# A change to a kernel

A Trainium2 kernel in raw Bass. Each change is traced through the code before it is run; then its result is given, and at the end why.

## The inputs

From the reference program:

~~~python
kernel_name = 'mk_gps_d1_gnn_r8_6ba634'
~~~

The reference program's inputs, by name, type and shape:

~~~text
x: float32 [6250, 256]
src: int32 [200000]
dst: int32 [200000]
L0_gnn_W_l: float32 [256, 256]
L0_gnn_b_l: float32 [256]
L0_gnn_W_r: float32 [256, 256]
L0_gnn_W_ln: float32 [256, 256]
L0_mix_w_qkv: float32 [256, 768]
L0_mix_b_qkv: float32 [768]
L0_mix_kln_g: float32 [32]
L0_mix_kln_b: float32 [32]
L0_mix_vln_g: float32 [32]
L0_mix_vln_b: float32 [32]
L0_mix_w1: float32 [256, 256]
L0_mix_b1: float32 [256]
L0_mix_w2: float32 [256, 256]
L0_mix_b2: float32 [256]
L0_ffn_Wr: float32 [256, 8]
L0_ffn_W1s: float32 [256, 1024]
L0_ffn_b1s: float32 [1024]
L0_ffn_W2s: float32 [1024, 256]
L0_ffn_b2s: float32 [256]
L0_ffn_W1p: float32 [8, 256, 1024]
L0_ffn_b1p: float32 [8, 1024]
L0_ffn_W2p: float32 [8, 1024, 256]
L0_ffn_b2p: float32 [8, 256]
~~~

## The kernel

This version passes the check below. Parts that the changes do not touch are left out, as marked.

~~~python
import concourse.bass as bass
from concourse import mybir
from contextlib import ExitStack
F32 = mybir.dt.float32
I32 = mybir.dt.int32
U32 = mybir.dt.uint32
ALU = mybir.AluOpType
ACT = mybir.ActivationFunctionType
AX = mybir.AxisListType.X
RMAX = bass.bass_isa.ReduceOp.max
IND = bass.IndirectOffsetOnAxis
ds = bass.ds
P = 128
NODES, D = 6250, 256
EDGES = 200000
NT = -(-NODES // P)
NP = NT * P
KD = D // P
U = 8
NG = -(-EDGES // (P * U))
HEADS, HC = 8, 32
NH2 = 2 * HEADS
F = 1024
KF = F // P
E, TOPK = 8, 2
STEPS = NT * TOPK + E
PADROWS = NP + P
SLOTS = (E - 1) * NP + (STEPS - NT) * P
EPS = 1e-5
XCH = 7
RW = D + 2
class Own:
    def __init__(self, eng, sem, ready):
        self.eng, self.sem, self.ready = eng, sem, ready
        self.done = eng.alloc_register("own_done")
        eng.reg_mov(self.done, 0)
    def step(self, ins, constant_wait=False):
        ins.then_inc(self.sem, 1)
        self.eng.reg_add(self.done, self.done, 1)
        if constant_wait:
            self.eng.wait_ge(*self.ready)
        self.eng.wait_ge(self.sem, self.done)
def gps_layer(nc, x, idx, dst, wl, bl, wr, wln, wkv, bkv, wq, bq, kvg, kvb, w1, b1, w2, b2, wrt,
# ... lines 44 to 46 left out
    with ctx:
        def sb(name, shape, dt=F32):
            return ctx.enter_context(nc.sbuf_tensor(name, shape, dt))
        def pb(name, shape):
            return ctx.enter_context(nc.psum_tensor(name, shape, F32))
        def sem(name):
            return ctx.enter_context(nc.semaphore(name))
        xn_d = nc.dram_tensor("xn_d", [NP, D], F32, kind="Internal").ap()
        xf_d = nc.dram_tensor("xf_d", [PADROWS, D], F32, kind="Internal").ap()
        slot_d = nc.dram_tensor("slot_d", [SLOTS, 2], I32, kind="Internal").ap()
# ... lines 57 to 69 left out
        tabf_s = sb("tabf_s", [1, 5, P])
# ... lines 71 to 90 left out
        x_s = region[:, 0:NT * D].rearrange("p (t d) -> p t d", d=D)
        w2p_s = region[:, :].rearrange("p (e j d) -> p e j d", e=E, d=D)
        late = sb("late", [P, NT * RW])
        agg_s = late[:, :].rearrange("p (t d) -> p t d", d=RW)
        dst_s = sb("dst_s", [P, NG * U], I32)
        idx_s = [sb(f"idx_s{h}", [P, U], I32) for h in range(2)]
        ring = [sb(f"ring{h}", [P, U, RW]) for h in range(2)]
        onehot = sb("onehot", [P, U, P])
        tile_i = sb("tile_i", [1, 2 * NG], I32)
        ext_s = onehot[:, 0:4, :].rearrange("p a b -> p (a b)")[:, 0:2 * NG]
        extr_s = onehot[:, 4:8, :].rearrange("p a b -> p (a b)")[:, 0:2 * NG]
        span_s = sb("span_s", [1, 2 * NG], I32)
        w1p_s = [late[:, h * KD * F:(h + 1) * KD * F].rearrange("p (k f) -> p k f", f=F) for h in range(2)]
        b2p_s, xg_s, yg_s = ([late[:, 2 * KD * F + (2 * i + h) * D:][:, 0:D] for h in range(2)] for i in range(3))
        slot_s = [sb(f"slot_s{h}", [P, 2], I32) for h in range(2)]
        b1p_s = [sb(f"b1p_s{h}", [P, KF]) for h in range(2)]
        work = sb("work", [P, 4, 2 * D])
        cen_s, sq_s, kvn_s, kvh_s = (work[:, i, :] for i in range(4))
        hid_s = work[:, 0:2, :].rearrange("p a (b c) -> p (a b) c", c=P)
        t1_s, t2_s, t3_s, t4_s = (work[:, 2 + i // 2, i % 2 * D:(i % 2 + 1) * D] for i in range(4))
        xt_s = sb("xt_s", [P, 4, P])
        xft_s = sb("xft_s", [P, KD, P])
        act_s = sb("act_s", [P, 4, P])
        xnr_s = sb("xnr_s", [P, D])
        mean_s = sb("mean_s", [P, D])
        st_s = sb("st_s", [P, XCH, 6])
        mv_s = sb("mv_s", [P, XCH, 2])
        ve_s = sb("ve_s", [P, NH2])
        sd_s = sb("sd_s", [P, NH2])
# ... lines 120 to 125 left out
        ohp_s = sb("ohp_s", [P, TOPK, E])
        sel_s = sb("sel_s", [P, E])
        base_s = sb("base_s", [P, E])
        rv_s = sb("rv_s", [P, 16])
        posi_s = sb("posi_s", [P, TOPK], I32)
        pay_s = sb("pay_s", [P, TOPK, 2], I32)
        tabi_s = sb("tabi_s", [1, 2, P], I32)
        nti_s = sb("nti_s", [1, 2, E], I32)
        ntf_s = sb("ntf_s", [1, 4, E])
        p_agg = pb("p_agg", [P, 512])
        p_t = pb("p_t", [P, 4, P])
        p_a = pb("p_a", [P, 4, P])
        p_b = pb("p_b", [P, 2, D])
        p_c = pb("p_c", [P, 2, D])
        p_h = [pb(f"p_h{i}", [P, 4, P]) for i in range(2)]
        p_y = pb("p_y", [P, 2, D])
        p_kv = p_a[:, :, :].rearrange("p a b -> p (a b)")
        names = """wts const xin xn xnst aggz ext extr span own_dve
            idx0 idx1 oneh pass_ added used0 used1
            kvx kvt kvtc proj cen sq ssq ve sd rsr kvh kvs kvm at atc bqk bqc m1p m1 c1p c1
            xr xnr mean tm tc sage mix1 relu g1 gnn mix2 x2 ve2 sd2 xf xfst txf xfc lg h gl y o ost
            mx ex sel cnt pay sc tab w2p
            slot0 slot1 w1p0 w1p1 xg0 xg1 yt ytc yh ygl yy yg0 yg1 scat""".split()
        S = {n: sem(f"s_{n}") for n in names}
        s_row = [[sem(f"s_row{h}_{u}") for u in range(U)] for h in range(2)]
        block = ctx.enter_context(nc.Block())
        def rows(ap, t, n=P):
            return ap[ds(t * n, n), :]
        loads = [(id_s[:, :], ident), (triu_s[:, :], triu), (valid_s[:, :], valid), (iota_s[:, :], iota),
                 (tcol_s[:, :], tcol), (eoff_s[:, :], eoff), (dst_s[:, :], dst), (wl_s[:, :, :], wl),
# ... lines 156 to 160 left out
        WTS = 16 * len(loads)
        @block.sync
        def _(sp):
            for c in range(NT // XCH):
                if c:
                    sp.wait_ge(S["xin"], 16 * c)
                sp.dma_start(x_s[:, c * XCH:(c + 1) * XCH, :],
                             x[c * XCH * P:(c + 1) * XCH * P, :].rearrange("(t p) d -> p t d", p=P)
                             ).then_inc(S["xin"], 16)
                if c == 0:
                    for to, of in loads:
                        sp.dma_start(to, of).then_inc(S["wts"], 16)
            sp.wait_ge(S["const"], 3)
            sp.dma_start(xf_d[NP:PADROWS, :], zero_s[:, :]).then_inc(S["xfst"], 16)
            sp.dma_start(out[NP:NP + P // 2, :], zero_s[0:P // 2, :]).then_inc(S["ost"], 16)
            sp.wait_ge(S["xnst"], 16 * (NT // XCH))
            sp.dma_start(w2p_s, w2p.rearrange("e (j p) d -> p e j d", p=P)).then_inc(S["w2p"], 16)
            def load_idx(it):
                for h in range(2):
                    sp.wait_ge(S[f"used{h}"], it + 1)
                    sp.dma_start(idx_s[h][:, :], idx[ds(2 * it + h, 1), :, :].squeeze(0)
                                 ).then_inc(S[f"idx{h}"], 16)
            with sp.Fori(0, NT) as it:
                sp.wait_ge(S["kvt"], it + 1)
                sp.dma_start(xnr_s[:, :], rows(xn_d, it)).then_inc(S["kvx"], 16)
                load_idx(it)
            with sp.Fori(NT, NG // 2) as it:
                load_idx(it)
            with sp.Fori(0, NT) as p:
                sp.wait_ge(S["x2"], p + 1)
                sp.dma_start(xr_s[:, :], rows(x, p)).then_inc(S["xr"], 16)
                sp.dma_start(xnr_s[:, :], rows(xn_d, p)).then_inc(S["xnr"], 16)
                sp.wait_ge(S["xf"], p + 1)
                sp.dma_start(rows(xf_d, p), xf_s[:, :]).then_inc(S["xfst"], 16)
                sp.wait_ge(S["o"], p + 2)
                sp.dma_start(rows(out, p), o_s[:, :]).then_inc(S["ost"], 16)
            sp.wait_ge(S["tab"], 1)
            sp.wait_ge(S["sc"], 16 * (2 * NT + 1))
            with sp.Fori(0, STEPS // 2) as it:
                for h in range(2):
                    s = 2 * it + h
                    e = sp.value_load(tabi_s[0:1, 0, ds(s, 1)], min_val=0, max_val=E - 1)
                    o = sp.value_load(tabi_s[0:1, 1, ds(s, 1)], min_val=0, max_val=SLOTS - P)
                    sp.wait_ge(S["scat"], 16 * s + 16)
                    sp.dma_start(slot_s[h][:, :], slot_d[ds(o, P), :]).then_inc(S[f"slot{h}"], 16)
                    sp.dma_start(w1p_s[h][:, :, :], w1p[ds(e, 1), :, :].squeeze(0).rearrange("(k p) f -> p k f", p=P)
                                 ).then_inc(S[f"w1p{h}"], 16)
                    sp.dma_start(b1p_s[h][:, :], b1p[ds(e, 1), :, :].squeeze(0)).then_inc(S[f"w1p{h}"], 16)
                    sp.dma_start(b2p_s[h][:, :], b2p[ds(e, 1), :].to_broadcast([P, D])).then_inc(S[f"w1p{h}"], 16)
        @block.gpsimd
        def _(pool):
            nc.gpsimd.memset(ones_s[:, :], 1.0).then_inc(S["const"], 1)
            nc.gpsimd.memset(zero_s[:, :], 0.0).then_inc(S["const"], 1)
            nc.gpsimd.memset(ring[0][:, :, D:RW], 1.0)
            nc.gpsimd.memset(ring[1][:, :, D:RW], 1.0).then_inc(S["const"], 1)
            pool.dma_start(slot_d.rearrange("(p c) w -> p (c w)", p=P), slot0.rearrange("(p c) w -> p (c w)", p=P)
                           ).then_inc(S["sc"], 16)
            pool.wait_ge(S["const"], 3)
            for i in (2, 3):
                pool.dma_start(out[NP + i * P // 4:NP + (i + 1) * P // 4, :], zero_s[0:P // 4, :]
                               ).then_inc(S["scat"], 16)
            pool.wait_ge(S["ext"], 1)
            nc.gpsimd.partition_all_reduce(extr_s[:, :], ext_s[:, :], P, RMAX).then_inc(S["extr"], 1)
# ... lines 224 to 228 left out
            with pool.Fori(0, NG // 2) as it:
                for h in range(2):
                    pool.wait_ge(S["const"], 3)
                    pool.wait_ge(S[f"idx{h}"], turn16)
                    pool.wait_ge(S[f"used{h}"], turn)
                    for u in range(U):
                        pool.indirect_dma_start(
                            out=ring[h][:, u, 0:D], out_offset=None, in_=xn_d,
                            in_offset=IND(ap=idx_s[h][:, u:u + 1], axis=0)).then_inc(s_row[h][u], 16)
                pool.reg_add(turn, turn, 1)
                pool.reg_add(turn16, turn16, 16)
            pool.wait_ge(S["sc"], 16)
            pool.reg_mov(turn, 1)
            with pool.Fori(0, NT) as p:
                pool.wait_ge(S["const"], 3)
                pool.wait_ge(S["pay"], turn)
                for k in range(TOPK):
                    pool.indirect_dma_start(out=slot_d, out_offset=IND(ap=posi_s[:, k:k + 1], axis=0),
                                            in_=pay_s[:, k, :], in_offset=None).then_inc(S["sc"], 16)
                pool.reg_add(turn, turn, 1)
            pool.wait_ge(S["xfst"], 16 * NT + 16)
            pool.wait_ge(S["ost"], 16 * NT + 16)
            pool.reg_mov(turn, 1)
            pool.reg_mov(turn16, 16)
            turn2 = pool.alloc_register("turn2")
            pool.reg_mov(turn2, 2)
            done16 = pool.alloc_register("done16")
            pool.reg_mov(done16, 32)
            with pool.Fori(0, STEPS // 2) as it:
                for h in range(2):
                    pool.wait_ge(S["const"], 3)
                    pool.wait_ge(S[f"slot{h}"], turn16)
                    pool.indirect_dma_start(out=xg_s[h][:, :], out_offset=None, in_=xf_d,
                                            in_offset=IND(ap=slot_s[h][:, 0:1], axis=0)).then_inc(S[f"xg{h}"], 16)
                    pool.wait_ge(S["const"], 3)
                    pool.wait_ge(S[f"yg{h}"], turn if h == 0 else turn2)
                    pool.wait_ge(S["scat"], done16)
                    pool.indirect_dma_start(out=out, out_offset=IND(ap=slot_s[h][:, 0:1], axis=0),
                                            in_=yg_s[h][:, :], in_offset=None, compute_op=ALU.add
                                            ).then_inc(S["scat"], 16)
                    pool.reg_add(done16, done16, 16)
                pool.reg_add(turn, turn, 1)
                pool.reg_add(turn2, turn2, 1)
                pool.reg_add(turn16, turn16, 16)
            pool.wait_ge(S["scat"], 16 * STEPS + 32)
        @block.scalar
        def _(act):
            for n in ("kvtc", "sq"):
                act.sem_inc(S[n], 1)
            with act.Fori(0, NT // XCH) as c:
                act.wait_ge(S["ve"], c + 1)
                nc.scalar.activation(sd_s[:, 0:XCH], ve_s[:, 0:XCH], ACT.Sqrt).then_inc(S["sd"], 1)
                act.wait_ge(S["xn"], c + 1)
                act.dma_start(xn_d[ds(c * (XCH * P), XCH * P), :].rearrange("(t p) d -> p t d", p=P),
                              x_s[:, ds(c * XCH, XCH), :]).then_inc(S["xnst"], 16)
            with act.Fori(0, NT) as it:
                act.wait_ge(S["kvt"], it + 2)
                act.wait_ge(S["proj"], it + 1)
                nc.scalar.activation(xt_s[:, 0:2, :], p_t[:, 0:2, :], ACT.Copy).then_inc(S["kvtc"], 1)
                act.wait_ge(S["cen"], it + 2)
                nc.scalar.activation(sq_s[:, :], cen_s[:, :], ACT.Square).then_inc(S["sq"], 1)
                act.wait_ge(S["ve"], NT // XCH + 1 + it)
                nc.scalar.activation(sd_s[:, :], ve_s[:, :], ACT.Sqrt).then_inc(S["sd"], 1)
            act.wait_ge(S["bqk"], 1)
            nc.scalar.activation(c_s[:, 0:2], p_h[1][:, 0, 0:2], ACT.Copy).then_inc(S["bqc"], 1)
            for n in ("tc", "relu", "g1", "xfc", "gl", "ex"):
                act.sem_inc(S[n], 1)
            with act.Fori(0, NT) as p:
                act.wait_ge(S["tm"], p + 1)
                act.wait_ge(S["mix1"], p + 1)
                nc.scalar.activation(xt_s[:, :, :], p_t[:, :, :], ACT.Copy).then_inc(S["tc"], 1)
                act.wait_ge(S["sage"], p + 2)
                act.wait_ge(S["mix2"], p + 1)
# ... lines 302 to 311 left out
                act.wait_ge(S["cnt"], p + 1)
                nc.scalar.activation(xft_s[:, :, :], p_t[:, 0:KD, :], ACT.Copy).then_inc(S["xfc"], 1)
                act.wait_ge(S["mx"], p + 1)
                nc.scalar.activation(rt_s[:, 0, :], p_c[:, 0, 0:E], ACT.Exp, bias=rv_s[:, 1:2],
                                     accum_out=rv_s[:, 2:3]).then_inc(S["ex"], 1)
                act.wait_ge(S["y"], p + 1)
                for j in range(KF):
                    act.wait_ge(S["h"], p * KF + j + 1)
                    nc.scalar.activation(hid_s[:, j, :], p_h[j % 2][:, 0, :], ACT.Gelu,
                                         bias=b1s_s[:, j:j + 1]).then_inc(S["gl"], 1)
            act.sem_inc(S["ytc"], 1)
            act.sem_inc(S["ygl"], 1)
            with act.Fori(0, STEPS // 2) as it:
                for h in range(2):
                    s = 2 * it + h
                    act.wait_ge(S["yt"], s + 1)
                    act.wait_ge(S["yh"], s * KF + 1)
                    nc.scalar.activation(xft_s[:, :, :], p_t[:, 0:KD, :], ACT.Copy).then_inc(S["ytc"], 1)
                    act.wait_ge(S["yy"], s + 1)
                    act.wait_ge(S[f"w1p{h}"], 48 * (it + 1))
                    for j in range(KF):
                        act.wait_ge(S["yh"], s * KF + j + 2)
                        nc.scalar.activation(hid_s[:, j, :], p_h[j % 2][:, 0, :], ACT.Gelu,
                                             bias=b1p_s[h][:, j:j + 1]).then_inc(S["ygl"], 1)
        @block.vector
        def _(dve):
            V = nc.vector
            own = Own(dve, S["own_dve"], (S["const"], 3))
            for n in ("cen", "ssq", "x2", "o", "yg1"):
                dve.sem_inc(S[n], 1)
            V.memset(agg_s[:, :, :], 0.0)
            with dve.Fori(0, NT // XCH) as c:
                dve.wait_ge(S["xin"], 16 * c + 16)
                for j in range(XCH):
                    i = V.bn_stats(st_s[:, j, :], x_s[:, ds(c * XCH + j, 1), :])
                own.step(i, True)
                for j in range(XCH):
                    i = V.bn_aggr(mv_s[:, j, :], st_s[:, j, :])
                own.step(i)
                V.tensor_scalar(ve_s[:, 0:XCH], mv_s[:, :, 1:2].squeeze(2), EPS, None, ALU.add).then_inc(S["ve"], 1)
                dve.wait_ge(S["sd"], c + 1)
                own.step(V.reciprocal(rs_s[:, 0:XCH], sd_s[:, 0:XCH]))
# ... lines 354 to 359 left out
            own.step(V.tensor_reduce(ext_s[:, NG:], dst_s[:, :].rearrange("p (g u) -> p g u", u=U), AX, ALU.min))
            V.tensor_scalar(ext_s[:, NG:], ext_s[:, NG:], -1.0, None, ALU.mult).then_inc(S["ext"], 1)
            dve.wait_ge(S["extr"], 1)
            own.step(V.tensor_copy(tile_i[0:1, 0:NG], extr_s[0:1, 0:NG]))
# ... lines 364 to 370 left out
            dve.wait_ge(S["span"], 1)
            def aggregate(it, h):
                g = 2 * it + h
                hi = dve.value_load(span_s[0:1, ds(g, 1)], min_val=1, max_val=NT)
                lo = dve.value_load(span_s[0:1, ds(g + NG, 1)], min_val=0, max_val=NT - 1)
                with dve.Fori(lo, hi) as t:
                    t = dve.snap(t, min_val=0, max_val=NT - 1)
                    dve.wait_ge(S["pass_"], q)
                    V.scalar_tensor_tensor(
                        out=onehot[:, :, :], in0=dst_s[:, ds(g * U, U)].unsqueeze(2).to_broadcast([P, U, P]),
                        scalar=tcol_s[:, ds(t, 1)], in1=iota_s[:, :].unsqueeze(1).to_broadcast([P, U, P]),
                        op0=ALU.subtract, op1=ALU.is_equal).then_inc(S["oneh"], 1)
                    dve.wait_ge(S["added"], q)
                    dve.reg_add(q, q, 1)
                    dve.wait_ge(S["pass_"], q)
                    a = agg_s[:, ds(t, 1), :]
                    V.tensor_tensor(a, a, p_agg[:, 0:RW].unsqueeze(1), ALU.add).then_inc(S["added"], 1)
            with dve.Fori(0, NT) as it:
                aggregate(it, 0)
# ... lines 390 to 393 left out
                V.tensor_tensor(cen_s[:, :].rearrange("p (g c) -> p g c", c=HC), kv3,
                                hm_s[:, :].unsqueeze(2).to_broadcast([P, NH2, HC]), ALU.subtract).then_inc(S["cen"], 1)
                dve.wait_ge(S["sq"], it + 2)
                V.tensor_reduce(ve_s[:, :], sq_s[:, :].rearrange("p (g c) -> p g c", c=HC), AX, ALU.add
                                ).then_inc(S["ssq"], 1)
                dve.wait_ge(S["ssq"], it + 2)
                V.tensor_scalar(ve_s[:, :], ve_s[:, :], 1.0 / HC, EPS, ALU.mult, ALU.add).then_inc(S["ve"], 1)
                dve.wait_ge(S["sd"], NT // XCH + 1 + it)
                own.step(V.reciprocal(rs_s[:, :], sd_s[:, :]))
# ... lines 403 to 433 left out
            V.tensor_copy(m1_s[:, :, :], p_h[0][:, :, :].rearrange("p (c a) b -> p c (a b)", c=2))
            V.tensor_tensor(c1_s[:, :], p_h[1][:, 1, 0:2], b1_s[:, :], ALU.add).then_inc(S["c1"], 1)
            with dve.Fori(NT, NG // 2) as it:
                for h in range(2):
                    aggregate(it, h)
            with dve.Fori(0, NT) as p:
# ... lines 440 to 451 left out
                own.step(V.tensor_tensor(t4_s[:, :], t3_s[:, :], b2_s[:, :], ALU.add))
                V.tensor_tensor(x2_s[:, :], t2_s[:, :], t4_s[:, :], ALU.add).then_inc(S["x2"], 1)
                dve.wait_ge(S["x2"], p + 2)
                own.step(V.bn_stats(st_s[:, 0, :], x2_s[:, :]), True)
                own.step(V.bn_aggr(mv_s[:, 0, :], st_s[:, 0, :]))
                V.tensor_scalar(ve_s[:, 0:1], mv_s[:, 0, 1:2], EPS, None, ALU.add).then_inc(S["ve2"], 1)
                dve.wait_ge(S["sd2"], p + 1)
                own.step(V.reciprocal(rs_s[:, 0:1], sd_s[:, 0:1]))
# ... lines 460 to 463 left out
                own.step(V.reduce_max(rv_s[:, 0:1], p_c[:, 0, 0:E], AX))
                V.tensor_scalar(rv_s[:, 1:2], rv_s[:, 0:1], -1.0, None, ALU.mult).then_inc(S["mx"], 1)
                dve.wait_ge(S["ex"], p + 2)
                own.step(V.reciprocal(rv_s[:, 3:4], rv_s[:, 2:3]))
# ... lines 468 to 490 left out
                own.step(V.tensor_tensor(t1_s[:, :], p_y[:, 0, :], x2_s[:, :], ALU.add))
                V.tensor_tensor(o_s[:, :], t1_s[:, :], b2s_s[:, :], ALU.add).then_inc(S["o"], 1)
            own.step(V.tensor_tensor(ntf_s[:, 0, :], base_s[0:1, :], eoff_s[0:1, :], ALU.subtract))
            own.step(V.tensor_scalar(nti_s[:, 0, :], ntf_s[:, 0, :], float(P - 1), None, ALU.add))
# ... lines 495 to 501 left out
            for e in range(E - 1):
                end = ntf_s[:, 3, e:e + 1]
                own.step(V.tensor_scalar(tabf_s[:, 2, :], step_no, end, ntf_s[:, 1, e:e + 1], ALU.is_ge, ALU.mult))
                own.step(V.tensor_tensor(tabf_s[:, 1, :], tabf_s[:, 1, :], tabf_s[:, 2, :], ALU.add))
                own.step(V.scalar_tensor_tensor(out=tabf_s[:, 3, :], in0=step_no, scalar=end,
                                                in1=tabf_s[:, 0, :], op0=ALU.is_ge, op1=ALU.add))
                own.step(V.tensor_copy(tabf_s[:, 0, :], tabf_s[:, 3, :]))
            own.step(V.tensor_tensor(tabf_s[:, 2, :], step_no, tabf_s[:, 1, :], ALU.subtract))
            own.step(V.tensor_scalar(tabf_s[:, 2, :], tabf_s[:, 2, :], float(P), None, ALU.mult))
            own.step(V.tensor_copy(tabi_s[:, 0, :], tabf_s[:, 0, :]))
            V.scalar_tensor_tensor(out=tabi_s[:, 1, :], in0=tabf_s[:, 0, :], scalar=float(NP),
                                   in1=tabf_s[:, 2, :], op0=ALU.mult, op1=ALU.add).then_inc(S["tab"], 1)
            with dve.Fori(0, STEPS // 2) as it:
                for h in range(2):
                    s = 2 * it + h
                    gate = slot_s[h][:, 1:2].bitcast(F32)
                    dve.wait_ge(S[f"w1p{h}"], 48 * it + 48)
                    dve.wait_ge(S[f"slot{h}"], 16 * it + 16)
                    own.step(V.tensor_scalar((t1_s, t2_s)[h][:, :], b2p_s[h][:, :], gate, None, ALU.mult))
                    dve.wait_ge(S["yy"], s + 2)
                    dve.wait_ge(S["scat"], 16 * s + 16)
                    V.scalar_tensor_tensor(out=yg_s[h][:, :], in0=p_y[:, 0, :], scalar=gate, in1=(t1_s, t2_s)[h][:, :],
                                           op0=ALU.mult, op1=ALU.add).then_inc(S[f"yg{h}"], 1)
        @block.tensor
        def _(pe):
            mm = nc.tensor.matmul
            pe.wait_ge(S["wts"], WTS)
            pe.wait_ge(S["const"], 3)
            pe.wait_ge(S["span"], 1)
            for n in ("kvt", "proj", "kvs", "pass_", "used0", "used1"):
                pe.sem_inc(S[n], 1)
            q = pe.alloc_register("passes_pe")
            pe.reg_mov(q, 1)
            def aggregate(it, h):
                g = 2 * it + h
                hi = pe.value_load(span_s[0:1, ds(g, 1)], min_val=1, max_val=NT)
# ... lines 538 to 546 left out
                mm(p_c[:, 1, 0:2], id_s[:, :], ring[h][:, 0, D:RW], start=False, stop=False,
                   skip_group_check=True).then_inc(S[f"used{h}"], 1)
            def transpose(to, of):
                return nc.tensor.transpose(to, of, id_s[:, :])
            for bank in (p_b, p_c):
                mm(bank[:, 0, :], zero_s[:, 0:P], zero_s[:, :], start=True, stop=False, skip_group_check=True)
            with pe.Fori(0, NT) as it:
# ... lines 554 to 559 left out
                pe.wait_ge(S["kvtc"], it + 2)
                pe.wait_ge(S["cen"], it + 1)
                for k in range(KD):
                    mm(p_kv, xt_s[:, k, :], wkv_s[:, k, :], start=k == 0, stop=False)
                mm(p_kv, ones_s[0:1, :], bkv_s[:, :], start=False, stop=True).then_inc(S["proj"], 1)
                aggregate(it, 1)
                pe.wait_ge(S["kvh"], it + 1)
# ... lines 567 to 601 left out
            with pe.Fori(0, NT) as p:
# ... lines 603 to 617 left out
                m.then_inc(S["sage"], 1)
                pe.wait_ge(S["gl"], p * KF + 1)
                for j in range(KD):
                    for k in range(KD):
# ... lines 622 to 624 left out
                pe.wait_ge(S["relu"], p + 2)
                pe.wait_ge(S["x2"], p + 1)
                for j in range(KD):
                    m = mm(p_b[:, 0, :], act_s[:, j, :], wln_s[:, j, :], start=j == 0, stop=j == KD - 1)
# ... lines 629 to 641 left out
                m.then_inc(S["lg"], 1)
                def up(j):
                    pe.wait_ge(S["gl"], p * KF + max(j - 1, 0) + 1)
                    for k in range(KD):
                        m = mm(p_h[j % 2][:, 0, :], w1s_s[:, k, j * P:(j + 1) * P], xft_s[:, k, :],
                               start=k == 0, stop=k == KD - 1)
                    m.then_inc(S["h"], 1)
                def down(j):
                    pe.wait_ge(S["gl"], p * KF + j + 2)
                    return mm(p_y[:, 0, :], hid_s[:, j, :], w2s_s[:, j, :], start=j == 0, stop=j == KF - 1)
                up(0)
                up(1)
                for j in range(KF):
                    m = down(j)
                    if j + 2 < KF:
                        up(j + 2)
                m.then_inc(S["y"], 1)
                pe.wait_ge(S["sel"], p + 1)
                mm(p_c[:, 0, E:2 * E], triu_s[:, :], sel_s[:, :], start=True, stop=True)
                mm(p_c[:, 0, 2 * E:3 * E], ones_s[:, :], sel_s[:, :], start=True, stop=True).then_inc(S["cnt"], 1)
            pe.sem_inc(S["yh"], 1)
            pe.sem_inc(S["yy"], 1)
            pe.wait_ge(S["w2p"], 16)
            pe.wait_ge(S["tab"], 1)
            with pe.Fori(0, STEPS // 2) as it:
                for h in range(2):
                    s = 2 * it + h
                    e = pe.value_load(tabi_s[0:1, 0, ds(s, 1)], min_val=0, max_val=E - 1)
                    pe.wait_ge(S[f"xg{h}"], 16 * it + 16)
                    pe.wait_ge(S["ytc"], s + 1)
                    for k in range(KD):
                        m = transpose(p_t[:, k, :], xg_s[h][:, k * P:(k + 1) * P])
                    m.then_inc(S["yt"], 1)
                    pe.wait_ge(S["ytc"], s + 2)
                    pe.wait_ge(S[f"w1p{h}"], 48 * it + 48)
                    pe.wait_ge(S[f"yg{1 - h}"], it + 1)
                    def up(j):
                        pe.wait_ge(S["ygl"], s * KF + max(j - 1, 0) + 1)
                        for k in range(KD):
                            m = mm(p_h[j % 2][:, 0, :], w1p_s[h][:, k, j * P:(j + 1) * P], xft_s[:, k, :],
                                   start=k == 0, stop=k == KD - 1)
                        m.then_inc(S["yh"], 1)
                    def down(j):
                        pe.wait_ge(S["ygl"], s * KF + j + 2)
                        return mm(p_y[:, 0, :], hid_s[:, j, :],
                                  w2p_s[:, ds(e, 1), j, :].squeeze(1), start=j == 0, stop=j == KF - 1)
                    up(0)
                    up(1)
                    for j in range(KF):
                        m = down(j)
                        if j + 2 < KF:
                            up(j + 2)
                    m.then_inc(S["yy"], 1)
_WEIGHTS = ["wl", "bl", "wr", "wln", "wkv", "bkv", "wq", "bq", "kvg", "kvb", "w1", "b1", "w2", "b2", "wrt",
            "w1s", "b1s", "w2s", "b2s", "w1p", "b1p", "w2p", "b2p"]
_CONSTS = ["ident", "triu", "valid", "iota", "tcol", "eoff", "hmask", "slot0"]
def kernel(**inputs):
    import numpy as np
    import concourse.bacc as bacc
    from concourse.bass_utils import run_bass_kernel_spmd as run
    v = {k: np.asarray(a) for k, a in inputs.items()}
    def by_rows(w):
        return w.reshape(w.shape[0] // P, P, -1).transpose(1, 0, 2)
    def column(b):
        return b.reshape(-1, P).T
    def wide(b):
        return np.broadcast_to(b.reshape(1, -1), (P, b.size))
    qkv = v["L0_mix_w_qkv"].reshape(D, HEADS, 3, HC)
# ... lines 710 to 716 left out
    slot0 = np.zeros((SLOTS, 2), np.int32)
# ... lines 718 to 748 left out
    for name in ["x", "idx", "dst"] + _WEIGHTS + _CONSTS:
        arr = np.ascontiguousarray(a[name])
        arrays[f"in_{name}"] = arr
        args[name] = nc.dram_tensor(f"in_{name}", arr.shape, mybir.dt.from_np(arr.dtype), kind="ExternalInput").ap()
    out = nc.dram_tensor("out_rows", (PADROWS, D), F32, kind="ExternalOutput").ap()
# ... lines 754 to 757 left out
~~~

## The check

Each version is built for the chip and then run in the instruction-level simulator with its race detector on. The run must end, and the outputs must be finite and agree with the reference within bounds. A version can fail by a data race, a semaphore race, a deadlock, NaN or inf, wrong values, a read of memory that it has not written, or a refusal by the build. The simulator fills memory that was never written with NaN and refuses most reads of bytes that still belong to an earlier tile. The race detector takes semaphore waits and drains, with what follows from them, as order. Queue order serves between TensorE's matmuls and transposes, except in the row-tile case below; on another engine it does not order a compute instruction's write after an earlier compute instruction's read, whatever the distance. It also counts as data races, when nothing orders them, two engines on one PSUM bank and 32-partition quadrant, reads included; two matmuls from different row tiles of one tiling mode into one bank and quadrant; and two Pool instructions in which different Q7 cores both read or both write the same 16 partitions, the cores being counted from each operand's start partition. A wait on an engine's compute instruction covers its earlier compute instructions. Most reads of SBUF or PSUM bytes last written under another tensor's name are refused, padding included.

## Change 1, to the kernel above

~~~diff
--- before.py
+++ after.py
@@ -24,8 +24,9 @@
 KF = F // P
 E, TOPK = 8, 2
 STEPS = NT * TOPK + E
+AHEAD = 2
 PADROWS = NP + P
-SLOTS = (E - 1) * NP + (STEPS - NT) * P
+SLOTS = (E - 1) * NP + (STEPS + AHEAD - NT) * P
 EPS = 1e-5
 XCH = 7
 RW = D + 2
@@ -101,15 +102,25 @@
         extr_s = onehot[:, 4:8, :].rearrange("p a b -> p (a b)")[:, 0:2 * NG]
         span_s = sb("span_s", [1, 2 * NG], I32)
         w1p_s = [late[:, h * KD * F:(h + 1) * KD * F].rearrange("p (k f) -> p k f", f=F) for h in range(2)]
-        b2p_s, xg_s, yg_s = ([late[:, 2 * KD * F + (2 * i + h) * D:][:, 0:D] for h in range(2)] for i in range(3))
-        slot_s = [sb(f"slot_s{h}", [P, 2], I32) for h in range(2)]
-        b1p_s = [sb(f"b1p_s{h}", [P, KF]) for h in range(2)]
+        after = 2 * KD * F
+        xg_s, yg_s, gb2_s = ([late[:, after + (2 * i + h) * D:][:, 0:D] for h in range(2)] for i in range(3))
+        after += 6 * D
+        b2p_s = late[:, after:after + E * D].rearrange("p (e d) -> p e d", d=D)
+        b1p_s = late[:, after + E * D:after + E * (D + KF)].rearrange("p (e j) -> p e j", j=KF)
+        after += E * (D + KF)
+        slots_s = late[:, after:after + 2 * (STEPS + AHEAD)].bitcast(I32).rearrange("p (s w) -> p s w", w=2)
+        tick_s = [late[0:1, after + 2 * (STEPS + AHEAD) + h * KF:][:, 0:KF] for h in range(2)]
+        gtok_s = [sb(f"gtok_s{h}", [P, 1], I32) for h in range(2)]
+        stok_s = [sb(f"stok_s{h}", [P, 1], I32) for h in range(2)]
+        gate_s = [sb(f"gate_s{h}", [P, 1]) for h in range(2)]
+        b1_h = [sb(f"b1_h{h}", [P, KF]) for h in range(2)]
         work = sb("work", [P, 4, 2 * D])
         cen_s, sq_s, kvn_s, kvh_s = (work[:, i, :] for i in range(4))
         hid_s = work[:, 0:2, :].rearrange("p a (b c) -> p (a b) c", c=P)
         t1_s, t2_s, t3_s, t4_s = (work[:, 2 + i // 2, i % 2 * D:(i % 2 + 1) * D] for i in range(4))
         xt_s = sb("xt_s", [P, 4, P])
         xft_s = sb("xft_s", [P, KD, P])
+        yxt_s = (xft_s[:, :, :], xt_s[:, 0:KD, :])
         act_s = sb("act_s", [P, 4, P])
         xnr_s = sb("xnr_s", [P, D])
         mean_s = sb("mean_s", [P, D])
@@ -129,7 +140,7 @@
         rv_s = sb("rv_s", [P, 16])
         posi_s = sb("posi_s", [P, TOPK], I32)
         pay_s = sb("pay_s", [P, TOPK, 2], I32)
-        tabi_s = sb("tabi_s", [1, 2, P], I32)
+        tabi_s = sb("tabi_s", [1, 3, P], I32)
         nti_s = sb("nti_s", [1, 2, E], I32)
         ntf_s = sb("ntf_s", [1, 4, E])
         p_agg = pb("p_agg", [P, 512])
@@ -140,12 +151,13 @@
         p_h = [pb(f"p_h{i}", [P, 4, P]) for i in range(2)]
         p_y = pb("p_y", [P, 2, D])
         p_kv = p_a[:, :, :].rearrange("p a b -> p (a b)")
+        y_bank = (p_y, p_b)
         names = """wts const xin xn xnst aggz ext extr span own_dve
             idx0 idx1 oneh pass_ added used0 used1
             kvx kvt kvtc proj cen sq ssq ve sd rsr kvh kvs kvm at atc bqk bqc m1p m1 c1p c1
             xr xnr mean tm tc sage mix1 relu g1 gnn mix2 x2 ve2 sd2 xf xfst txf xfc lg h gl y o ost
             mx ex sel cnt pay sc tab w2p
-            slot0 slot1 w1p0 w1p1 xg0 xg1 yt ytc yh ygl yy yg0 yg1 scat""".split()
+            slots bp w1p0 w1p1 gtok0 gtok1 bias0 bias1 xg0 xg1 yt ytc yh ygl yy yg0 yg1 scat""".split()
         S = {n: sem(f"s_{n}") for n in names}
         s_row = [[sem(f"s_row{h}_{u}") for u in range(U)] for h in range(2)]
         block = ctx.enter_context(nc.Block())
@@ -196,17 +208,31 @@
                 sp.dma_start(rows(out, p), o_s[:, :]).then_inc(S["ost"], 16)
             sp.wait_ge(S["tab"], 1)
             sp.wait_ge(S["sc"], 16 * (2 * NT + 1))
+            sp.dma_start(b1p_s, b1p.rearrange("e p j -> p e j")).then_inc(S["bp"], 16)
+            sp.dma_start(b2p_s, b2p.unsqueeze(0).to_broadcast([P, E, D])).then_inc(S["bp"], 16)
+            flag = sp.alloc_register("flag")
+            def load_w1p(h, s):
+                e = sp.value_load(tabi_s[0:1, 0, ds(s, 1)], min_val=0, max_val=E - 1)
+                sp.dma_start(w1p_s[h][:, :, :], w1p[ds(e, 1), :, :].squeeze(0).rearrange("(k p) f -> p k f", p=P)
+                             ).then_inc(S[f"w1p{h}"], 16)
+            for h in range(2):
+                load_w1p(h, h)
+            with sp.Fori(0, STEPS + AHEAD) as s:
+                o = sp.value_load(tabi_s[0:1, 1, ds(s, 1)], min_val=0, max_val=SLOTS - P)
+                sp.dma_start(slots_s[:, ds(s, 1), :].squeeze(1), slot_d[ds(o, P), :]).then_inc(S["slots"], 16)
             with sp.Fori(0, STEPS // 2) as it:
                 for h in range(2):
                     s = 2 * it + h
-                    e = sp.value_load(tabi_s[0:1, 0, ds(s, 1)], min_val=0, max_val=E - 1)
-                    o = sp.value_load(tabi_s[0:1, 1, ds(s, 1)], min_val=0, max_val=SLOTS - P)
-                    sp.wait_ge(S["scat"], 16 * s + 16)
-                    sp.dma_start(slot_s[h][:, :], slot_d[ds(o, P), :]).then_inc(S[f"slot{h}"], 16)
-                    sp.dma_start(w1p_s[h][:, :, :], w1p[ds(e, 1), :, :].squeeze(0).rearrange("(k p) f -> p k f", p=P)
-                                 ).then_inc(S[f"w1p{h}"], 16)
-                    sp.dma_start(b1p_s[h][:, :], b1p[ds(e, 1), :, :].squeeze(0)).then_inc(S[f"w1p{h}"], 16)
-                    sp.dma_start(b2p_s[h][:, :], b2p[ds(e, 1), :].to_broadcast([P, D])).then_inc(S[f"w1p{h}"], 16)
+                    same = sp.value_load(tabi_s[0:1, 2, ds(s + AHEAD, 1)], min_val=0, max_val=1)
+                    sp.reg_mov(flag, same)
+                    with sp.If_lt(flag, 1):
+                        sp.wait_ge(S["yh"], s * KF + KF)
+                        load_w1p(h, s + AHEAD)
+                    with sp.Else():
+                        sp.wait_ge(S["yh"], s * KF + KF)
+                        sp.dma_start(tick_s[h], w1p[0, 0:1, 0:KF]).then_inc(S[f"w1p{h}"], 16)
+            for h in range(2):
+                sp.wait_ge(S[f"w1p{h}"], 16 * (STEPS // 2 + 1))
         @block.gpsimd
         def _(pool):
             nc.gpsimd.memset(ones_s[:, :], 1.0).then_inc(S["const"], 1)
@@ -248,29 +274,36 @@
                 pool.reg_add(turn, turn, 1)
             pool.wait_ge(S["xfst"], 16 * NT + 16)
             pool.wait_ge(S["ost"], 16 * NT + 16)
-            pool.reg_mov(turn, 1)
-            pool.reg_mov(turn16, 16)
+            def gather(h):
+                pool.indirect_dma_start(out=xg_s[h][:, :], out_offset=None, in_=xf_d,
+                                        in_offset=IND(ap=gtok_s[h][:, 0:1], axis=0)).then_inc(S[f"xg{h}"], 16)
+            for h in range(2):
+                pool.wait_ge(S[f"gtok{h}"], 1)
+                gather(h)
             turn2 = pool.alloc_register("turn2")
             pool.reg_mov(turn2, 2)
+            tile1 = pool.alloc_register("tile1")
+            pool.reg_mov(tile1, 1)
             done16 = pool.alloc_register("done16")
             pool.reg_mov(done16, 32)
             with pool.Fori(0, STEPS // 2) as it:
                 for h in range(2):
                     pool.wait_ge(S["const"], 3)
-                    pool.wait_ge(S[f"slot{h}"], turn16)
-                    pool.indirect_dma_start(out=xg_s[h][:, :], out_offset=None, in_=xf_d,
-                                            in_offset=IND(ap=slot_s[h][:, 0:1], axis=0)).then_inc(S[f"xg{h}"], 16)
+                    pool.wait_ge(S[f"gtok{h}"], turn2)
+                    pool.wait_ge(S["yt"], tile1)
+                    gather(h)
                     pool.wait_ge(S["const"], 3)
-                    pool.wait_ge(S[f"yg{h}"], turn if h == 0 else turn2)
+                    pool.wait_ge(S[f"yg{h}"], turn2)
                     pool.wait_ge(S["scat"], done16)
-                    pool.indirect_dma_start(out=out, out_offset=IND(ap=slot_s[h][:, 0:1], axis=0),
+                    pool.indirect_dma_start(out=out, out_offset=IND(ap=stok_s[h][:, 0:1], axis=0),
                                             in_=yg_s[h][:, :], in_offset=None, compute_op=ALU.add
                                             ).then_inc(S["scat"], 16)
                     pool.reg_add(done16, done16, 16)
-                pool.reg_add(turn, turn, 1)
+                    pool.reg_add(tile1, tile1, 1)
                 pool.reg_add(turn2, turn2, 1)
-                pool.reg_add(turn16, turn16, 16)
             pool.wait_ge(S["scat"], 16 * STEPS + 32)
+            for h in range(2):
+                pool.wait_ge(S[f"xg{h}"], 16 * (STEPS // 2 + 1))
         @block.scalar
         def _(act):
             for n in ("kvtc", "sq"):
@@ -319,25 +352,26 @@
                     act.wait_ge(S["h"], p * KF + j + 1)
                     nc.scalar.activation(hid_s[:, j, :], p_h[j % 2][:, 0, :], ACT.Gelu,
                                          bias=b1s_s[:, j:j + 1]).then_inc(S["gl"], 1)
-            act.sem_inc(S["ytc"], 1)
-            act.sem_inc(S["ygl"], 1)
+            act.sem_inc(S["ygl"], 2)
+            def copy_xt(s, h):
+                act.wait_ge(S["yt"], s + 1)
+                nc.scalar.activation(yxt_s[h], p_t[:, 0:KD, :], ACT.Copy).then_inc(S["ytc"], 1)
+            copy_xt(0, 0)
             with act.Fori(0, STEPS // 2) as it:
                 for h in range(2):
                     s = 2 * it + h
-                    act.wait_ge(S["yt"], s + 1)
-                    act.wait_ge(S["yh"], s * KF + 1)
-                    nc.scalar.activation(xft_s[:, :, :], p_t[:, 0:KD, :], ACT.Copy).then_inc(S["ytc"], 1)
-                    act.wait_ge(S["yy"], s + 1)
-                    act.wait_ge(S[f"w1p{h}"], 48 * (it + 1))
+                    act.wait_ge(S[f"bias{h}"], it + 1)
                     for j in range(KF):
-                        act.wait_ge(S["yh"], s * KF + j + 2)
+                        act.wait_ge(S["yh"], s * KF + j + 1)
                         nc.scalar.activation(hid_s[:, j, :], p_h[j % 2][:, 0, :], ACT.Gelu,
-                                             bias=b1p_s[h][:, j:j + 1]).then_inc(S["ygl"], 1)
+                                             bias=b1_h[h][:, j:j + 1]).then_inc(S["ygl"], 1)
+                        if j == KF // 2:
+                            copy_xt(s + 1, 1 - h)
         @block.vector
         def _(dve):
             V = nc.vector
             own = Own(dve, S["own_dve"], (S["const"], 3))
-            for n in ("cen", "ssq", "x2", "o", "yg1"):
+            for n in ("cen", "ssq", "x2", "o", "yg0", "yg1"):
                 dve.sem_inc(S[n], 1)
             V.memset(agg_s[:, :, :], 0.0)
             with dve.Fori(0, NT // XCH) as c:
@@ -509,19 +543,39 @@
             own.step(V.tensor_tensor(tabf_s[:, 2, :], step_no, tabf_s[:, 1, :], ALU.subtract))
             own.step(V.tensor_scalar(tabf_s[:, 2, :], tabf_s[:, 2, :], float(P), None, ALU.mult))
             own.step(V.tensor_copy(tabi_s[:, 0, :], tabf_s[:, 0, :]))
+            V.tensor_tensor(tabi_s[:, 2, AHEAD:P], tabf_s[:, 0, AHEAD:P], tabf_s[:, 0, 0:P - AHEAD], ALU.is_equal)
             V.scalar_tensor_tensor(out=tabi_s[:, 1, :], in0=tabf_s[:, 0, :], scalar=float(NP),
                                    in1=tabf_s[:, 2, :], op0=ALU.mult, op1=ALU.add).then_inc(S["tab"], 1)
+            def tokens(h, s):
+                V.tensor_copy(gtok_s[h][:, :], slots_s[:, ds(s, 1), 0:1].squeeze(1)).then_inc(S[f"gtok{h}"], 1)
+            def biases(h, s):
+                e = dve.value_load(tabi_s[0:1, 0, ds(s, 1)], min_val=0, max_val=E - 1)
+                own.step(V.tensor_copy(gate_s[h][:, :], slots_s[:, ds(s, 1), 1:2].squeeze(1).bitcast(F32)), True)
+                own.step(V.tensor_scalar(gb2_s[h], b2p_s[:, ds(e, 1), :].squeeze(1), gate_s[h][:, :], None, ALU.mult),
+                         True)
+                V.tensor_copy(b1_h[h][:, :], b1p_s[:, ds(e, 1), :].squeeze(1)).then_inc(S[f"bias{h}"], 1)
+            dve.wait_ge(S["tab"], 1)
+            dve.wait_ge(S["bp"], 32)
+            dve.wait_ge(S["slots"], 16 * (STEPS + AHEAD))
+            for h in range(2):
+                tokens(h, h)
+            for h in range(2):
+                biases(h, h)
             with dve.Fori(0, STEPS // 2) as it:
                 for h in range(2):
                     s = 2 * it + h
-                    gate = slot_s[h][:, 1:2].bitcast(F32)
-                    dve.wait_ge(S[f"w1p{h}"], 48 * it + 48)
-                    dve.wait_ge(S[f"slot{h}"], 16 * it + 16)
-                    own.step(V.tensor_scalar((t1_s, t2_s)[h][:, :], b2p_s[h][:, :], gate, None, ALU.mult))
-                    dve.wait_ge(S["yy"], s + 2)
+                    dve.wait_ge(S["const"], 3)
+                    dve.wait_ge(S[f"xg{h}"], 16 * it + 16)
+                    tokens(h, s + AHEAD)
+                    dve.wait_ge(S["const"], 3)
                     dve.wait_ge(S["scat"], 16 * s + 16)
-                    V.scalar_tensor_tensor(out=yg_s[h][:, :], in0=p_y[:, 0, :], scalar=gate, in1=(t1_s, t2_s)[h][:, :],
+                    own.step(V.tensor_copy(stok_s[h][:, :], slots_s[:, ds(s, 1), 0:1].squeeze(1)))
+                    dve.wait_ge(S["yy"], s + 1)
+                    V.scalar_tensor_tensor(out=yg_s[h][:, :], in0=y_bank[h][:, 0, :], scalar=gate_s[h][:, :], in1=gb2_s[h],
                                            op0=ALU.mult, op1=ALU.add).then_inc(S[f"yg{h}"], 1)
+                    dve.wait_ge(S["const"], 3)
+                    dve.wait_ge(S[f"yg{h}"], it + 2)
+                    biases(h, s + AHEAD)
         @block.tensor
         def _(pe):
             mm = nc.tensor.matmul
@@ -659,39 +713,45 @@
                 pe.wait_ge(S["sel"], p + 1)
                 mm(p_c[:, 0, E:2 * E], triu_s[:, :], sel_s[:, :], start=True, stop=True)
                 mm(p_c[:, 0, 2 * E:3 * E], ones_s[:, :], sel_s[:, :], start=True, stop=True).then_inc(S["cnt"], 1)
-            pe.sem_inc(S["yh"], 1)
-            pe.sem_inc(S["yy"], 1)
             pe.wait_ge(S["w2p"], 16)
             pe.wait_ge(S["tab"], 1)
+            def transposes(s, h, n):
+                pe.wait_ge(S[f"xg{h}"], 16 * n)
+                for k in range(KD):
+                    m = transpose(p_t[:, k, :], xg_s[h][:, k * P:(k + 1) * P])
+                m.then_inc(S["yt"], 1)
+            def up(s, h, j):
+                pe.wait_ge(S["ygl"], s * KF + j + 1)
+                for k in range(KD):
+                    m = mm(p_h[j % 2][:, 0, :], w1p_s[h][:, k, j * P:(j + 1) * P], yxt_s[h][:, k, :],
+                           start=k == 0, stop=k == KD - 1)
+                m.then_inc(S["yh"], 1)
+            def ready(s, h, n):
+                pe.wait_ge(S["ytc"], s + 1)
+                pe.wait_ge(S[f"w1p{h}"], 16 * n)
+            transposes(0, 0, 1)
+            ready(0, 0, 1)
+            up(0, 0, 0)
+            up(0, 0, 1)
             with pe.Fori(0, STEPS // 2) as it:
                 for h in range(2):
                     s = 2 * it + h
                     e = pe.value_load(tabi_s[0:1, 0, ds(s, 1)], min_val=0, max_val=E - 1)
-                    pe.wait_ge(S[f"xg{h}"], 16 * it + 16)
-                    pe.wait_ge(S["ytc"], s + 1)
-                    for k in range(KD):
-                        m = transpose(p_t[:, k, :], xg_s[h][:, k * P:(k + 1) * P])
-                    m.then_inc(S["yt"], 1)
-                    pe.wait_ge(S["ytc"], s + 2)
-                    pe.wait_ge(S[f"w1p{h}"], 48 * it + 48)
-                    pe.wait_ge(S[f"yg{1 - h}"], it + 1)
-                    def up(j):
-                        pe.wait_ge(S["ygl"], s * KF + max(j - 1, 0) + 1)
-                        for k in range(KD):
-                            m = mm(p_h[j % 2][:, 0, :], w1p_s[h][:, k, j * P:(j + 1) * P], xft_s[:, k, :],
-                                   start=k == 0, stop=k == KD - 1)
-                        m.then_inc(S["yh"], 1)
-                    def down(j):
-                        pe.wait_ge(S["ygl"], s * KF + j + 2)
-                        return mm(p_y[:, 0, :], hid_s[:, j, :],
-                                  w2p_s[:, ds(e, 1), j, :].squeeze(1), start=j == 0, stop=j == KF - 1)
-                    up(0)
-                    up(1)
+                    pe.wait_ge(S[f"yg{h}"], it + 1)
                     for j in range(KF):
-                        m = down(j)
+                        pe.wait_ge(S["ygl"], s * KF + j + 3)
+                        m = mm(y_bank[h][:, 0, :], hid_s[:, j, :], w2p_s[:, ds(e, 1), j, :].squeeze(1),
+                               start=j == 0, stop=j == KF - 1)
+                        if j == KF - 1:
+                            m.then_inc(S["yy"], 1)
+                        if j + 2 == KF:
+                            ready(s + 1, 1 - h, it + 1 + h)
                         if j + 2 < KF:
-                            up(j + 2)
-                    m.then_inc(S["yy"], 1)
+                            up(s, h, j + 2)
+                        else:
+                            up(s + 1, 1 - h, j + 2 - KF)
+                        if j == KF // 2 - 1:
+                            transposes(s + 1, 1 - h, it + 1 + h)
 _WEIGHTS = ["wl", "bl", "wr", "wln", "wkv", "bkv", "wq", "bq", "kvg", "kvb", "w1", "b1", "w2", "b2", "wrt",
             "w1s", "b1s", "w2s", "b2s", "w1p", "b1p", "w2p", "b2p"]
 _CONSTS = ["ident", "triu", "valid", "iota", "tcol", "eoff", "hmask", "slot0"]
~~~

### Trace

1. The hunks in order.
 - Constants: AHEAD=2; SLOTS grows.
 - SBUF: b1p_s, b2p_s, slots_s, tick_s and gb2_s go into `late`. New tensors are gtok_s, stok_s, gate_s, b1_h. yxt_s alternates xft_s and xt_s; tabi_s gains a row.
 - PSUM and semaphores: y_bank=(p_y, p_b); slot0/1 become slots, bp, gtok, bias.
 - SP: all slot rows prefetched; w1p loads two steps ahead, skipped when the expert repeats.
 - Pool: gathers run two steps ahead.
 - ACT: ygl starts at 2; copy_xt is placed mid-step.
 - DVE: tokens, biases, a third table row.
 - PE: ups and transposes of step s+1 are issued inside step s.

2. Sizes. NT=49, NP=6272, STEPS=106, KF=8, KD=2. SLOTS = 7·6272+59·128 = 51456 = 128·402, so the `(p c)` split is exact. `late` holds 49·258 = 12642 floats. The layout takes 4096, +1536=5632, +2048=7680, +64=7744, +216=7960, +16=7976, so it fits without overlap. New SBUF growth is about 0.6 KiB; the total cannot be formed because allocations are left out. Semaphores number 88 names plus 16, under the 256 on the core, of which some are reserved.

3. Can step 107 read past slot_d? An expert holds at most 6272 rows, padding included, 49 tiles. The other seven then hold at least 6272 of the 12544 assignments, so expert 7 starts at tile 49 or later. The whole of slot_d is first filled from slot0, whose size follows SLOTS. Its fill values beyond zeros are left out.

4. Table row 2. `tabi_s[:, 2, AHEAD:P]` compares expert s with s-2; SP reads indices 2..107 only, all written. The next instruction increments tab, and a wait on it covers this one. tabf row 0 was settled by an earlier own.step.

5. Is `late` free when SP loads into it? SP waits tab, after all DVE aggregation work. DVE waits tab itself before gb2_s and yg_s writes. PE is held by xg, itself behind gtok from DVE. slots_s is `late` bitcast, so the written name is the same. bp totals 32 and is waited at 32; slots totals 16·108 and is waited at that, so no partial count is trusted.

6. w1p on SP. Two initial loads give w1p0=w1p1=16. At s=0 SP waits yh≥8: all ups of step 0 have read w1p_s[0]. Then either the load for step 2 or tick raises w1p0 to 32. PE asks `ready(s + 1, 1 - h, it + 1 + h)`: s=0 needs w1p1≥16; s=1 needs w1p0≥32; s=105 needs w1p0≥864, the 54th increment, issued at s=104 behind yh≥840. One DMA per semaphore is in flight, since yh≥8s+8 follows PE's wait for the previous one. When `same` is 1 the buffer keeps the right expert. Tick rewrites are ordered by the same chain. SP drains both at 16·54. Both branches wait on yh, so the kept-weights path also stays in step. Lowering of If_lt and of the expression in each branch is the builder's matter.

7. p_h and ygl. Count = 2 + Gelus. up(s,j) waits 8s+j+1, which is Gelu 8s+j-2 done, the previous reader of p_h[j%2]. The first two pass on the initial 2. Is the last shared-FFN Gelu finished by then? PE's own earlier `down(7)` waited gl for it. Gelu(s,j) waits yh≥8s+j+1, exactly up(s,j), since yh lost its initial 1.

8. hid_s. down(s,j) waits 8s+j+3, Gelu (s,j) done. Can Gelu(s+1,0) overwrite block 0 early? It waits up(s+1,0), issued after down(s,6); block 1 waits up(s+1,1), after down(s,7); PE completes in program order. Closed. The last ups, step 106 j=0,1, need ygl≥849 and 850; the total is 2+848=850.

9. Transposes and xt. transposes(s+1) comes at j=3 of step s. p_t was last read by copy_xt(s), and PE passed ready(s), ytc≥s+1. For step 0 the old ytc wait is gone. PE now relies on xg0≥16 and tab: DVE waited ex, which on ACT follows xfc, so the earlier ACT reads of p_t are covered. copy_xt(s+1) waits yt≥s+2 and writes yxt_s[1-h], last read by ups of s-1; ACT already holds yh≥8s+5. Deadlock question at s=0: ACT stops after Gelu 4 for yt≥2; PE reaches transposes(1) after down(3) and up(5), needing only Gelu 3. No cycle. At s=105 copy_xt(106) needs yt≥107, supplied by the last transposes, with xg0≥864.

10. Output banks. p_b is 2 KiB, one bank, idle after the node loop; its former readers lie before tab or ex. down(s,0) waits yg{h}≥it+1: 1 at it=0 from DVE's sem_inc; at it=1 the value 2 means DVE has read step s-2's bank. DVE reads after yy≥s+1; yy lost its initial 1 and the waits dropped by one as well. While DVE reads p_y, PE writes p_b, p_h or p_t only. `start=j == 0` clears p_b's has_written bits first.

11. Pool and tokens. gtok{h}=1, gather 0 and 1. In loop s=0, DVE waits xg0≥16 before rewriting gtok_s[0], giving 2; Pool waits 2 and yt≥1, so xg_s[0] has been transposed. Middle, s=50 (it=25): gtok0≥27, yt≥51. Last, s=105: yt≥106, xg1 ends at 864, matching the drain. Does the gather for s+1 depend on PE step s? It sits in Pool step s-1, behind scatter s-2's issue, which needs nothing later from PE than yy of s-2; no cycle.

12. Scatter. done16=32+16s serialises accumulates. stok_s[h] and yg_s[h] are rewritten at s behind scat≥16s+16; scatter s-2 brings scat to 32+16(s-1)=16s+16. Exact. At s=0 the threshold 16 guards nothing, as no scatter has used the buffers. The stok copy is waited by own.step, and yg then releases Pool.

13. biases(h, s+2). DVE holds yg{h}≥it+2, so its read of gate_s and gb2_s is done. b1_h[h] was read by Gelus of s: yy≥s+1 implies downs that waited for all eight. The gate copy is waited before the scalar use, as a pointer scalar must be; the Trainium skill (VectorE: DVE Perf Modes) warns that an unwaited same-engine statistic is read stale. bias{h} = it+1 for ACT at each trip.

14. Operands. The new scalar_tensor_tensor takes one PSUM tensor and one SBUF tensor, legal under the Trainium skill's PSUM page. Token copies stay below 2^24, exact in fp32. All operands start at partition 0. Every new tensor is written before its first read.

15. Weighing. Counts and endings all agree. The riskiest access is the first transposes into p_t after the ytc release was removed, closed by tab plus the ex wait on DVE and PE's xg wait. The remaining risk is the branch lowering on SP and the unseen SBUF total. The forecast is a pass.

Verdict before the run: it passes the check (chance of passing: 80 in 100).

### Result

The version passed the check.

## Why change 1 passed

A near version failed with a data race:

~~~text
RaceCondition: Single-core race (core 0)
WRITE(late) without proper synchronization with prior op WRITE(late) that updates s_w1p0 to 32, but this WRITE only waited on s_w1p0 >= 16. Both are SDMA packets (numbered per (queue, engine) ring, over the whole run, in the order their producers registered them): prior is packets on HWDGE queue of SP (qSPDynamicHW) engines 0 (#590 on engine 0); current is packets on HWDGE queue of SP (qSPDynamicHW) engines 0 (#591 on engine 0): same ring (engine 0), but no packet from #590 up to (not including) #591 carries DMB or WB, and a bit on the later packet itself orders nothing before it. Remedy: DMB  [cut]
[cut]
~~~

From that version to this one:

~~~diff
--- before.py
+++ after.py
@@ -110,5 +110,5 @@
         after += E * (D + KF)
         slots_s = late[:, after:after + 2 * (STEPS + AHEAD)].bitcast(I32).rearrange("p (s w) -> p s w", w=2)
-        tick_s = late[0:1, after + 2 * (STEPS + AHEAD):][:, 0:KF]
+        tick_s = [late[0:1, after + 2 * (STEPS + AHEAD) + h * KF:][:, 0:KF] for h in range(2)]
         gtok_s = [sb(f"gtok_s{h}", [P, 1], I32) for h in range(2)]
         stok_s = [sb(f"stok_s{h}", [P, 1], I32) for h in range(2)]
@@ -231,5 +231,5 @@
                     with sp.Else():
                         sp.wait_ge(S["yh"], s * KF + KF)
-                        sp.dma_start(tick_s, w1p[0, 0:1, 0:KF]).then_inc(S[f"w1p{h}"], 16)
+                        sp.dma_start(tick_s[h], w1p[0, 0:1, 0:KF]).then_inc(S[f"w1p{h}"], 16)
             for h in range(2):
                 sp.wait_ge(S[f"w1p{h}"], 16 * (STEPS // 2 + 1))
~~~

The weak place is the dummy load used when an expert repeats: `sp.dma_start(tick_s[h], w1p[0, 0:1, 0:KF])`. It exists only to raise `s_w1p{h}`.

In the near version both halves wrote one `tick_s`. The message names two writes of `late` on one SP ring. The prior raises `s_w1p0` to 32, and the later one is ordered only behind `s_w1p0 >= 16`. Likely these are the ticks of steps 0 and 1. Before the second, SP waits `yh` ≥ 16, which is `up(1, 1, 7)`. PE issues that at j=5 of step 1, while `ready(s + 1, 1 - h, it + 1 + h)`, the wait for `s_w1p0` ≥ 32, comes at j=6. So that `yh` count does not show that tick 0 has landed. The message says that sharing a ring does not order these two writes without a barrier, and the Trainium skill's DMA page agrees.

With `tick_s[h]` the next writer of the same bytes is step s+2 at the earliest. Its `yh` wait counts ups issued after `ready` waited for that half's increment from step s, so the earlier write has landed. The w1p buffers are kept in order by the same chain. No printed instruction reads the values that the ticks write; the near version's effect on a chip was not run.

The trace in hindsight. The forecast was right. Step 6 decided it: "yh≥8s+8 follows PE's wait for the previous one" holds within one half, and 864 recounts as 1+53 increments of 16. It did not say that this chain fails between adjacent steps, so that separate `tick_s[h]` are what it needs; step 15 put the main risk at p_t instead.

Step 2's "about 0.6 KiB" fits the bytes added, 512+24+64 = 600 per partition; the old `slot_s` and `b1p_s` go away, and the printed shapes alone give 600-64-16 = 520.

The pass settles the doubts on branch lowering and the unseen SBUF total. Step 3 left the fill values of slot0 open, and they are not printed; its bound on `o` does not rest on them.

To carry over. When a DMA serves only to raise a semaphore, check its destination as a real write: if two semaphores' dummy loads share bytes, find a wait that proves the earlier one landed before the later is issued, since neither the ring nor a consumer's count taken before its own wait does so.
